# A change to a kernel

A Trainium2 kernel in raw Bass. Each change is traced through the code before it is run; then its result is given, and at the end why.

## The inputs

From the reference program:

~~~python
kernel_name = 'mk_vit_tower_d1_tok_img768_r4_e5d518'
~~~

The reference program's inputs, by name, type and shape:

~~~text
x: float32 [16, 2, 128, 128]
L0_tok_proj_w: float32 [192, 512]
L0_tok_proj_b: float32 [192]
L0_tok_pos_emb: float32 [1, 64, 192]
L0_attn_in_proj_w: float32 [768, 192]
L0_attn_conv_w: float32 [384, 1, 4]
L0_attn_conv_b: float32 [384]
L0_attn_x_proj_w: float32 [80, 384]
L0_attn_dt_proj_w: float32 [384, 48]
L0_attn_dt_proj_b: float32 [384]
L0_attn_A_log: float32 [384, 16]
L0_attn_D: float32 [384]
L0_attn_out_proj_w: float32 [192, 384]
L0_attn_alpha: float32 [384]
L0_attn_feature_gating: float32 [384]
L0_ffn_gate_w: float32 [8, 192]
L0_ffn_w1: float32 [8, 512, 192]
L0_ffn_w2: float32 [8, 192, 512]
L0_ffn_w3: float32 [8, 512, 192]
L0_ffn_ws1: float32 [512, 192]
L0_ffn_ws2: float32 [192, 512]
L0_ffn_ws3: float32 [512, 192]
~~~

## The kernel

This version passes the check below. Parts that the changes do not touch are left out, as marked.

~~~python
import numpy as np
import concourse.bass as bass
import concourse.mybir as mybir
from concourse.alu_op_type import AluOpType as ALU
from contextlib import ExitStack
F32 = mybir.dt.float32
F32R = mybir.dt.float32r
I32 = mybir.dt.int32
U32 = mybir.dt.uint32
ACT = mybir.ActivationFunctionType
AX = mybir.AxisListType
B, C_IN, IMG, PATCH = 16, 2, 128, 16
S = (IMG // PATCH) ** 2
D = 192
DA, DB = 128, D - 128
PD = C_IN * PATCH * PATCH
PK = PD // 128
T = B * S
TT = T // 128
G = 2
GT = T // G
GB = B // G
TPG = TT // G
I = 384
IC = I // 128
N = 16
R = 48
K = 4
NQ = 4
NB = N // NQ
PAIRS = TPG // 2
SLICES = NB * PAIRS
UNIT = 2 * NQ * 128
UNITS = G * IC * SLICES
ROW_B, ROW_C, XP = 64, 96, 112
SLOTS, DBUF = 4, 3
STAGED = 3
POOL_SLICES = 5
E = 8
HID = 512
HC = HID // 128
SLOT_TILES = (2 * T + E * 127) // 128
TILES = TT + SLOT_TILES
ROW = 2 * DA + 4
FIRST_EXPERT, WEIGHT, TOKEN = 2 * DA, 2 * DA + 1, 2 * DA + 3
EPS = 1e-5
PARAMS = K + 1 + 1 + N + 1 + 1 + 1
P_CW, P_CB, P_DTB, P_A, P_D, P_ALPHA, P_FG = 0, K, K + 1, K + 2, K + 2 + N, K + 3 + N, K + 4 + N
def program(nc, xT_d, projT_d, projb_d, pos_d, inT_d, par_d, xpT_d, dtT_d, outT_d, gateT_d, w13T_d, w2T_d, out_d):
    ctx = ExitStack()
    with ctx:
        def sb(name, shape, dt=F32):
            return ctx.enter_context(nc.sbuf_tensor(name, shape, dt))
        def sem(name):
            return ctx.enter_context(nc.semaphore(name))
        c_d = nc.dram_tensor("c_scratch", [G, NB, TPG, NQ, 128], F32).ap()
        rows_d = nc.dram_tensor("rows_scratch", [SLOT_TILES * 128, ROW], F32).ap()
# ... lines 58 to 78 left out
        LATE = 37376
# ... lines 80 to 103 left out
        ysb = place("ysb", [128, 2, D])
# ... lines 105 to 118 left out
        ident = sb("ident", [128, 128])
        ones = sb("ones", [128, 128])
        before = sb("before", [128, 128])
# ... lines 122 to 126 left out
        h0 = sb("h0", [128, TT, D])
        xn = sb("xn", [128, TT, ROW])
# ... lines 129 to 132 left out
        xnT = sb("xnT", [128, 2, T])
# ... lines 134 to 136 left out
        lg = place("lg", [128, TT, E + 2])
        sc = place("sc", [128, TT, E + 2])
        red = place("red", [128, 4, TT])
# ... lines 140 to 150 left out
        posf = place("posf", [128, 2, TT])
        pos_i = place("pos_i", [128, 2, TT], I32)
# ... lines 153 to 169 left out
        ps = ctx.enter_context(nc.psum_tensor("ps", [128, 8, 512], F32))
# ... lines 171 to 179 left out
        low_ok = sem("low_ok")
# ... lines 181 to 188 left out
        rstd_ok = sem("rstd_ok")
        xn_ok = sem("xn_ok")
        ends_ok = sem("ends_ok")
        xn_tr = sem("xn_tr")
        xnT_ok = sem("xnT_ok")
        in_mm = sem("in_mm")
        pads_ok = sem("pads_ok")
# ... lines 196 to 224 left out
        yT_ok = sem("yT_ok")
# ... lines 226 to 233 left out
        lg_ok = sem("lg_ok")
        top_ok = sem("top_ok")
# ... lines 236 to 239 left out
        pos_ok = sem("pos_ok")
# ... lines 241 to 244 left out
        x_high_ok = sem("x_high_ok")
        x_low_ok = sem("x_low_ok")
# ... lines 247 to 251 left out
        hT_ok = sem("hT_ok")
        down_mm = sem("down_mm")
        ysb_ok = sem("ysb_ok")
        y_st = [sem(f"y_st{r}") for r in range(2)]
        info_ld = sem("info_ld")
        slots_ok = sem("slots_ok")
        token_ok = sem("token_ok")
# ... lines 259 to 261 left out
        def pair_bank(p):
            return ps[:, 2 * p + 1, 0:2 * D].rearrange("p (q d) -> p q d", q=2)
        def with_output_bank(t):
            return ps[:, FBANK, 0:D] if t < TPG else pair_bank((t - TPG) // 2)[:, t % 2, :]
        ORDER = [(0, 0), (0, 1), (0, 2), (1, 0), (1, 1), (1, 2), (0, 3), (0, 4), (0, 5), (1, 3), (1, 4), (1, 5)]
        PROJ_BANK = [4, 5, 6, 7, 4, 5, 5, 6, 7, 7, 7, 7]
        YBANK, FBANK = 6, 7
# ... lines 269 to 277 left out
        sum_v = out_d.rearrange("(s p) d -> s p d", p=128)
        HALVES = [(0, 0), (0, 1), (8, 0), (1, 0), (2, 0), (2, 1), (3, 0), (3, 1), (4, 1), (1, 1), (4, 0), (5, 0),
                  (5, 1), (6, 0), (6, 1), (7, 0), (7, 1), (8, 1)]
        IN_SCAN, BY_POOL = 2, 5
        ENDS = [v for v in range(len(HALVES)) if HALVES[v][1]]
        def converted_at(s):
            first = CONVERTED + 2 * (s - FIRST_STEP)
            return range(first, min(first + 2, len(HALVES)))
        def low_at(s):
            first = BY_POOL + 1 + 2 * (s - FIRST_STEP)
            return range(first, min(first + 2, len(HALVES)))
        def high_part(act, v):
            e, half = HALVES[v]
            act.wait_ge(raw_ld[v], 16 * (1 + half))
            if half == 0:
                act.activation(w13[:, e, 0, :], w13_raw[e][:, 0, :], ACT.Copy).then_inc(high_ok, 1)
                return
            slot = ENDS.index(v) % STAGED
            if ENDS.index(v) >= STAGED:
                act.wait_ge(low_ok, ENDS[ENDS.index(v) - STAGED] + 1)
            act.activation(ends_high[DB:, slot, :], w13_raw[e][DB:, 1, :], ACT.Copy)
            act.activation(w13[0:DB, e, 2, :], w13_raw[e][0:DB, 1, :], ACT.Copy).then_inc(high_ok, 1)
        def low_part(eng, v):
            e, half = HALVES[v]
            eng.wait_ge(high_ok, v + 1)
            wait(eng, low_ok, v)
            rows, high = (slice(DB, 128), ends_high[DB:, ENDS.index(v) % STAGED, :].bitcast(F32)) if half else (
                slice(0, 128), w13[:, e, 0, :].bitcast(F32))
            eng.tensor_tensor(w13[rows, e, 1 + half, :], w13_raw[e][rows, half, :], high,
                              ALU.subtract).then_inc(low_ok, 1)
        def wait(eng, signal, count):
            if not isinstance(count, int) or count > 0:
                eng.wait_ge(signal, count)
        def early_x(s):
            if s < 2:
                return ps[:, YBANK:FBANK + 1, 128 * s:128 * (s + 1)]
            return xnT[:, :, 128 * s:128 * (s + 1)]
        block = ctx.enter_context(nc.Block())
        FIRST_STEP, CONVERTED = 2, 10
        LOOP_START = TT + 5
        assert (TILES - 2 - LOOP_START) % 2 == 0
        def stage_loop(eng, parts, between):
            def step(s, r, ends):
                for lag, part in parts:
                    if not ends or 0 <= s + lag < TILES:
                        part(s + lag, (r + lag) % 2)
            for s in range(FIRST_STEP, LOOP_START):
                between(s)
                step(s, s % 2, True)
            with eng.Fori(0, (TILES - 2 - LOOP_START) // 2) as j:
                for s in range(LOOP_START, LOOP_START + 2):
                    step(j * 2 + s, s % 2, False)
            for s in range(TILES - 2, TILES + 1):
                step(s, s % 2, True)
        @block.sync
        def _(sp):
# ... lines 334 to 368 left out
            LAST = UNITS - SLICES
# ... lines 370 to 407 left out
            load_half(17)
            sp.wait_ge(cs_ok, UNITS - 2)
            for e in range(5, E + 1):
                load_w2(e)
            def load_rows(n, r):
                wait(sp, xs_tr, n - 1)
                sp.dma_start(xs[:, r, :], rows_v[n][:, 0:2 * DA]).then_inc(xs_ld[r], 16)
            def store_shared(n):
                sp.wait_ge(ysb_ok, n + 1)
                sp.dma_start(sum_v[n], ysb[:, n % 2, :]).then_inc(y_st[n % 2], 16)
            EARLY = TT // 2 + 1
            for n in range(EARLY):
                store_shared(n)
            sp.wait_ge(scat_st, 16 * 2 * TT)
            for n in range(2):
                load_rows(n, n)
            sp.dma_start(info[:, :, :], rows_v[:, :, 2 * DA:].rearrange("s p d -> p s d")).then_inc(info_ld, 16)
            for n in range(EARLY, TT - 1):
                store_shared(n)
            for n in range(2, 4):
                load_rows(n, n % 2)
            store_shared(TT - 1)
            load_rows(4, 0)
            with sp.Fori(0, (SLOT_TILES - 5) // 2) as j:
                for n in range(5, 7):
                    load_rows(j * 2 + n, n % 2)
            sp.wait_ge(sum_st, 16 * SLOT_TILES)
        def inverse_deviation(pool, chain, n):
            pool.wait_ge(aggr_ok, n + 1)
            sl = slice(TPG * (n % G), TPG * (n % G) + TPG)
            if n == G:
                pool.tensor_scalar(negmean[:, :], mv[:, sl, 0], -1.0, None, ALU.mult)
            chain(pool.tensor_scalar(veps[:, sl], mv[:, sl, 1], EPS, 1.0, ALU.add, ALU.mult))
            pool.tensor_tensor(rstd[:, sl], veps[:, sl], neghalf[:, :], ALU.pow).then_inc(rstd_ok, 1)
# ... lines 442 to 455 left out
        def _(pool):
            link = [0]
            def chain(ins):
                link[0] += 1
                ins.then_inc(pool_c, 1)
                pool.wait_ge(pool_c, link[0])
# ... lines 462 to 485 left out
            for n in range(UNITS):
# ... lines 487 to 493 left out
                if n == 42:
                    inverse_deviation(pool, chain, G)
            pool.wait_ge(cs_ok, UNITS)
            for v in range(IN_SCAN, BY_POOL):
                low_part(pool, v)
            pool.wait_ge(low_ok, BY_POOL)
            inverse_deviation(pool, chain, G + 1)
            pool.wait_ge(pos_ok, 1)
            for t in range(TT):
                for k in range(2):
                    pool.indirect_dma_start(
                        out=rows_d, out_offset=bass.IndirectOffsetOnAxis(ap=pos_i[:, k, t:t + 1], axis=0),
                        in_=xn[:, t, :], in_offset=None).then_inc(scat_st, 16)
            def add_result(n, s, r):
                pool.tensor_copy(token_r[:, r:r + 1], token[:, n]).then_inc(token_ok, 1)
                pool.wait_ge(ysb_ok, s + 1)
                wait(pool, sum_st, s * 16 + 16 * -TT)
                pool.wait_ge(token_ok, s + (1 - TT))
                pool.sem_inc(add_start, 1)
                pool.indirect_dma_start(
                    out=out_d, out_offset=bass.IndirectOffsetOnAxis(ap=token_r[:, r:r + 1], axis=0),
                    in_=ysb[:, r, :], in_offset=None, compute_op=ALU.add).then_inc(sum_st, 16)
            pool.wait_ge(slots_ok, 1)
            for r in range(2):
                pool.wait_ge(y_st[r], 16 * TT // 2)
            add_result(slice(0, 1), TT, 0)
            with pool.Fori(0, SLOT_TILES // 2) as j:
                for n in range(1, 3):
                    add_result(bass.ds(j * 2 + n, 1), j * 2 + (n + TT), n % 2)
        def transposed_to_sbuf(act, n):
            g = n % G
            act.wait_ge(xn_tr, n + 1)
            banks, end = ((2, 3), DB) if n < G else ((4 if n > G else YBANK, FBANK), 128)
            act.activation(xnT[:, 0, g * GT:(g + 1) * GT], ps[:, banks[0], :], ACT.Copy).then_inc(xnT_ok, 1)
            if n <= G:
                act.activation(xnT[0:end, 1, g * GT:(g + 1) * GT], ps[0:end, banks[1], :], ACT.Copy).then_inc(xnT_ok, 1)
            if n >= G:
                act.wait_ge(xnT_ok, 2 * (n + 1))
        @block.scalar
        def _(act):
            link = [0]
            def chain(ins):
                link[0] += 1
                ins.then_inc(act_c, 1)
                act.wait_ge(act_c, link[0])
# ... lines 539 to 610 left out
            def y_transposed(z):
                act.wait_ge(nsum_mm, SLICES * (z + 1))
                if z >= 2:
                    act.wait_ge(ysum_mm, z - 1)
                act.activation(yT(z), summed_banks(z), ACT.Copy).then_inc(yT_ok, 1)
# ... lines 616 to 681 left out
            for t in range(TPG):
                last = act.activation(xn[:, t, 0:D], xn[:, t, 0:D], ACT.Copy, scale=rstd[:, t:t + 1]).then_inc(xn_ok, 1)
            act.wait_ge(xn_ok, TPG * (G + 1))
            act.activation(xn[:, 0:TPG, D:2 * DA], xn[:, 0:TPG, DA:D], ACT.Copy).then_inc(ends_ok, 1)
            for v in (3, 4):
                high_part(act, v)
            transposed_to_sbuf(act, G)
            def x_high(s, r):
                wait(act, up_c, s - 1)
                if isinstance(s, int) and s < TT:
                    source = early_x(s)
                else:
                    act.wait_ge(xs_tr, s + (1 - TT))
                    source = ps[:, 4, 0:256].rearrange("p (k n) -> p k n", k=2)
                act.activation(xs_high[:, r, :, :], source, ACT.Copy).then_inc(x_high_ok, 1)
            def silu(s, r):
                act.wait_ge(up_a, s + 1)
                wait(act, hm_ok, s - 1)
                act.activation(sa[:, r, :], ps[:, r, :], ACT.Silu).then_inc(sa_ok, 1)
            def h_copy(s, r):
                act.wait_ge(hm_tr, s + 1)
                act.activation(hT[:, r, :, :], ps[:, 5, :].rearrange("p (c n) -> p c n", c=HC),
                               ACT.Copy).then_inc(hT_ok, 1)
            def between(s):
                for v in converted_at(s):
                    high_part(act, v)
            x_high(0, 0)
            x_high(1, 1)
            act.preload_act_table_set("silu_and_others")
            for v in (5, 6):
                high_part(act, v)
            act.wait_ge(dbu_mm, UNITS)
            y_transposed(G * IC - 1)
            high_part(act, 7)
            silu(0, 0)
            high_part(act, 8)
            x_high(2, 0)
            silu(1, 1)
            high_part(act, 9)
            h_copy(0, 0)
            transposed_to_sbuf(act, G + 1)
            x_high(3, 1)
            act.preload_act_table_set("natural_log_exp_and_others")
            act.wait_ge(lmax_ok, 1)
            act.activation(sc[:, :, :], lg[:, :, :], ACT.Exp).then_inc(lexp_ok, 1)
            silu(2, 0)
            h_copy(1, 1)
            stage_loop(act, [(1, silu), (2, x_high), (0, h_copy)], between)
        @block.vector
        def _(dve):
            link = [0]
            def chain(ins):
                link[0] += 1
                ins.then_inc(dve_c, 1)
                dve.wait_ge(dve_c, link[0])
# ... lines 737 to 755 left out
            def normed(n):
                dve.wait_ge(rstd_ok, n + 1)
                for t in range(TPG * (n % G), TPG * (n % G) + TPG):
                    dve.tensor_scalar(xn[:, t, 0:D], h0[:, t, :], mv[:, t, 0:1], rstd[:, t:t + 1],
                                      ALU.subtract, ALU.mult).then_inc(xn_ok, 1)
                if n >= G:
                    dve.wait_ge(xn_ok, TPG * (n + 1))
                    tiles = slice(TPG * (n % G), TPG * (n % G) + TPG)
                    dve.tensor_copy(xn[:, tiles, D:2 * DA], xn[:, tiles, DA:D]).then_inc(ends_ok, 1)
            dve.memset(hp[:, :, :, :, 0:K - 1].rearrange("p g i b s -> p (g i b) s"), 0.0).then_inc(pads_ok, 1)
            dve.wait_ge(ld_pos, 48)
            chain(dve.tensor_tensor(posb[:, :], posb[:, :], projb[:, :], ALU.add))
# ... lines 768 to 828 left out
            def gated_sum(z):
                g, i = z // IC, z % IC
                dve.wait_ge(ysum_mm, z + 1)
                dve.wait_ge(gate_ok, g + 1)
                dve.tensor_tensor(sg[:, g, i, :], ps[:, YBANK, :], sg[:, g, i, :], ALU.mult).then_inc(y_ok, 1)
# ... lines 834 to 859 left out
            def second_rows():
                for p in range(2):
                    pair_with_output(p)
                for t in range(TPG, TT):
                    dve.wait_ge(h1_ok, TPG + (t - TPG) // 2 + 1)
                    last = dve.bn_stats(stats[:, t, :], h0[:, t, :])
                chain(last)
                for t in range(TPG, TT):
                    last = dve.bn_aggr(mv[:, t, :], stats[:, t, :])
                last.then_inc(aggr_ok, 1)
            def read_logits(g):
                dve.wait_ge(lg_mm, g + 1)
                tiles = slice(TPG * g, TPG * (g + 1))
                dve.tensor_copy(lg[:, tiles, 0:E], ps[:, 4, 0:TPG * E].rearrange("p (t e) -> p t e", t=TPG)
                                ).then_inc(lg_ok, 1)
            def largest(g):
                dve.wait_ge(lg_ok, g + 1)
                for t in range(TPG * g, TPG * (g + 1)):
                    last = dve.max(m8[:, t, :], lg[:, t, 0:E])
                last.then_inc(top_ok, 1)
            def largest_at(g):
                dve.wait_ge(top_ok, g + 1)
                for t in range(TPG * g, TPG * (g + 1)):
                    last = dve.max_index(ix[:, t, :], m8[:, t, :], lg[:, t, 0:E])
                chain(last)
            def shifted_logits():
                chain(dve.tensor_copy(lg[:, :, E:E + 2], m8[:, :, 0:2]))
                dve.tensor_tensor(lg[:, :, :], lg[:, :, :], m8[:, :, 0:1].to_broadcast([128, TT, E + 2]),
                                  ALU.subtract).then_inc(lmax_ok, 1)
            def one_hots():
                chain(dve.tensor_copy(ixf[:, :, :], ix[:, :, 0:2].rearrange("p t k -> p k t")))
                chain(dve.tensor_tensor(
                    hot[:, :, :, :].rearrange("p k t e -> p (k t) e"),
                    iota[:, 0:E].unsqueeze(1).to_broadcast([128, 2 * TT, E]),
                    ixf[:, :, :].rearrange("p k t -> p (k t)").unsqueeze(2).to_broadcast([128, 2 * TT, E]),
                    ALU.is_equal))
                chain(dve.tensor_tensor(msum[:, :, 1:].rearrange("p e t -> p t e"), hot[:, 0, :, :], hot[:, 1, :, :],
                                        ALU.add))
                dve.tensor_tensor_scan(mcum[:, :, :].rearrange("p e t -> p (e t)"),
                                       same_expert[:, :, :].rearrange("p e t -> p (e t)"),
                                       msum[:, :, :].rearrange("p e t -> p (e t)"), 0.0,
                                       ALU.mult, ALU.add).then_inc(mcum_ok, 1)
            def token_weights():
                dve.wait_ge(lexp_ok, 1)
                chain(dve.tensor_reduce(red[:, 1, :], sc[:, :, 0:E], AX.X, ALU.add))
                chain(dve.reciprocal(red[:, 1, :], red[:, 1, :]))
                chain(dve.tensor_tensor(sc[:, :, E:E + 2], sc[:, :, E:E + 2],
                                        red[:, 1, :].unsqueeze(2).to_broadcast([128, TT, 2]), ALU.mult))
                chain(dve.tensor_tensor(red[:, 2, :], sc[:, :, E], sc[:, :, E + 1], ALU.add))
                chain(dve.tensor_scalar(red[:, 2, :], red[:, 2, :], 1e-20, None, ALU.add))
                chain(dve.reciprocal(red[:, 2, :], red[:, 2, :]))
                dve.wait_ge(ids_ok, 1)
                dve.tensor_copy(xn[:, :, FIRST_EXPERT], ixf[:, 0, :])
                chain(dve.tensor_tensor(xn[:, :, WEIGHT:WEIGHT + 2], sc[:, :, E:E + 2],
                                        red[:, 2, :].unsqueeze(2).to_broadcast([128, TT, 2]), ALU.mult))
            def tile_counts():
                dve.wait_ge(rank_mm, 1)
                ranks = ps[:, 4, 0:E * (TT + 1)].rearrange("p (e t) -> p e t", e=E)
                dve.tensor_copy(rank[:, :, :], ranks[:, :, 0:TT].rearrange("p e t -> p t e"))
                chain(dve.tensor_copy(cnt[:, :], ranks[:, :, TT]))
                gt_v = gt[:, :].rearrange("p (e k) -> p e k", k=TT)
                chain(dve.tensor_tensor(gt_v, cnt[:, :].unsqueeze(2).to_broadcast([128, E, TT]),
                                        steps[:, :].unsqueeze(1).to_broadcast([128, E, TT]), ALU.is_gt))
                chain(dve.tensor_reduce(ntile[:, :], gt_v, AX.X, ALU.add))
                chain(dve.tensor_tensor_scan(tend[:, :], ones[:, 0:E], ntile[:, :], 0.0, ALU.mult, ALU.add))
                chain(dve.tensor_tensor(base[:, :], tend[:, :], ntile[:, :], ALU.subtract))
            def slots():
                chain(dve.tensor_scalar(base[:, :], base[:, :], 128.0, None, ALU.mult))
                chain(dve.tensor_tensor(rank[:, :, :], rank[:, :, :],
                                        base[:, :].unsqueeze(1).to_broadcast([128, TT, E]), ALU.add))
                for k in range(2):
                    last = dve.tensor_tensor(hot[:, k, :, :], hot[:, k, :, :], rank[:, :, :], ALU.mult)
                chain(last)
                chain(dve.tensor_reduce(posf[:, :, :], hot[:, :, :, :], AX.X, ALU.add))
                dve.tensor_copy(pos_i[:, :, :], posf[:, :, :]).then_inc(pos_ok, 1)
            def tile_experts():
                chain(dve.tensor_tensor(tcmp[:, :, :], iota[:, :].unsqueeze(2).to_broadcast([128, SLOT_TILES, E]),
                                        tend[:, :].unsqueeze(1).to_broadcast([128, SLOT_TILES, E]), ALU.is_ge))
                chain(dve.tensor_reduce(tef[:, :], tcmp[:, :, :], AX.X, ALU.add))
                chain(dve.tensor_scalar(tef[:, :], tef[:, :], float(E - 1), None, ALU.min))
                dve.tensor_copy(te[:, :], tef[:, :]).then_inc(te_ok, 1)
            def slot_weights():
                dve.wait_ge(info_ld, 16)
                dve.tensor_copy(token[:, :], info[:, :, TOKEN - 2 * DA])
                for k, same in enumerate((ALU.is_equal, ALU.not_equal)):
                    last = dve.tensor_tensor(chosen[:, k, :], info[:, :, FIRST_EXPERT - 2 * DA], tef[:, :], same)
                chain(last)
                for k in range(2):
                    last = dve.tensor_tensor(chosen[:, k, :], chosen[:, k, :], info[:, :, WEIGHT + k - 2 * DA],
                                             ALU.mult)
                chain(last)
                dve.tensor_tensor(weight[:, :], chosen[:, 0, :], chosen[:, 1, :], ALU.add).then_inc(slots_ok, 1)
                dve.wait_ge(slots_ok, 1)
                for r in range(2):
                    dve.wait_ge(y_st[r], 16 * TT // 2)
            def x_low(s, r):
                dve.wait_ge(x_high_ok, s + 1)
                if isinstance(s, int) and s < TT:
                    source = early_x(s)
                else:
                    source = ps[:, 4, 0:256].rearrange("p (k n) -> p k n", k=2)
                dve.tensor_tensor(xs_low[:, r, :, :], source, xs_high[:, r, :, :].bitcast(F32),
                                  ALU.subtract).then_inc(x_low_ok, 1)
            def gated(s, r):
                dve.wait_ge(up_c, s + 1)
                dve.wait_ge(sa_ok, s + 1)
                dve.tensor_tensor(hm[:, r, :], ps[:, 2 + r, :], sa[:, r, :], ALU.mult).then_inc(hm_ok, 1)
            def result(s, r):
                dve.wait_ge(down_mm, s + 1)
                if isinstance(s, int) and s < TT:
                    wait(dve, y_st[r], 16 * (s // 2))
                    dve.tensor_tensor(ysb[:, r, :], ps[:, 6 + r, 0:D], h0[:, s, :], ALU.add).then_inc(ysb_ok, 1)
                    return
                if not isinstance(s, int) or s >= TT + 2:
                    dve.wait_ge(sum_st, s * 16 + -16 * (TT + 1))
                n = slice(s - TT, s - TT + 1) if isinstance(s, int) else bass.ds(s + -TT, 1)
                dve.tensor_tensor(ysb[:, r, :], ps[:, 6 + r, 0:D], weight[:, n].to_broadcast([128, D]),
                                  ALU.mult).then_inc(ysb_ok, 1)
            def between(s):
                if s == FIRST_STEP + 1:
                    tile_experts()
                if s == TT + 1:
                    slot_weights()
                for v in low_at(s):
                    low_part(dve, v)
            read_logits(0)
            dve.wait_ge(cs_ok, UNITS - 1)
            dve.wait_ge(x_high_ok, 2)
            x_low(0, 0)
            x_low(1, 1)
            largest(0)
            largest_at(0)
            gated_sum(G * IC - 1)
            second_rows()
            gated(0, 0)
            x_low(2, 0)
            normed(G + 1)
            dve.wait_ge(xn_tr, G + 2)
            dve.tensor_copy(xnT[:, 1, GT:T], ps[:, FBANK, :]).then_inc(xnT_ok, 1)
            gated(1, 1)
            low_part(dve, BY_POOL)
            read_logits(1)
            largest(1)
            dve.wait_ge(top_ok, G)
            largest_at(1)
            shifted_logits()
            one_hots()
            token_weights()
            tile_counts()
            slots()
            x_low(3, 1)
            result(0, 0)
            gated(2, 0)
            stage_loop(dve, [(1, gated), (2, x_low), (-1, result)], between)
        @block.tensor
        def _(pe):
            def transposes(n):
                g = n % G
                if n < G:
                    banks, end = (2, 3), DB
                else:
                    banks, end = (4 if n > G else YBANK, FBANK), 128
                if n == 1:
                    pe.wait_ge(xnT_ok, 2)
                if n == G:
                    pe.wait_ge(y_ok, G * IC - 1)
                if n == G + 1:
                    pe.wait_ge(lg_ok, 1)
                for q in range(TPG):
                    pe.wait_ge(xn_ok, TPG * n + q + 1)
                    pe.transpose(ps[:, banks[0], 128 * q:128 * (q + 1)], xn[:, TPG * g + q, 0:DA], ident[:, :])
                if n >= G:
                    pe.wait_ge(ends_ok, n - G + 1)
                for q in range(TPG):
                    last = pe.transpose(ps[0:end, banks[1], 128 * q:128 * (q + 1)], xn[:, TPG * g + q, DA:DA + end],
                                        ident[:, :])
                last.then_inc(xn_tr, 1)
            pe.wait_ge(ld_proj, 16)
            for t in range(TT):
# ... lines 1039 to 1049 left out
            PROJ_FREE = {4: 1, 5: 2, 6: 6, 7: 3, 8: 4, 10: 10, 11: 11}
# ... lines 1051 to 1136 left out
            def summed(n):
                z, s = n // SLICES, n % SLICES
                pe.wait_ge(cs_ok, n + 1)
                if s == 0:
                    if z >= 2:
                        pe.wait_ge(yT_ok, z - 1)
                    else:
                        pe.wait_ge(uT_ok, 1) if z == 0 else pe.wait_ge(hidden_ok, 2 * IC + 1)
                for q in range(2):
                    t = 2 * (s % PAIRS) + q
                    for c in range(NQ):
                        at_state = (q * NQ + c) * 128
                        last = pe.matmul(summed_banks(z)[:, 128 * t:128 * (t + 1)],
                                         states[:, n % SLOTS, at_state:at_state + 128], ident[:, :],
                                         start=(s == 0 and q == 0 and c == 0), stop=True, is_transpose=True,
                                         skip_group_check=True)
                last.then_inc(nsum_mm, 1)
            def skip(z):
                g, i = z // IC, z % IC
                if z:
                    pe.wait_ge(y_ok, z)
                else:
                    pe.wait_ge(hidden_ok, 2 * IC + 2)
                if z == G * IC - 1:
                    pe.wait_ge(x_low_ok, 2)
                pe.matmul(ps[:, YBANK, :], diagD[:, i, :], hid[g][:, i, :], start=True, stop=True)
            def sum_after_skip(z):
                pe.wait_ge(yT_ok, z + 1)
                for q in range(TPG):
                    last = pe.matmul(ps[:, YBANK, 128 * q:128 * (q + 1)], yT(z)[:, 128 * q:128 * (q + 1)], ident[:, :],
                                     start=False, stop=True, is_transpose=True, skip_group_check=True)
                last.then_inc(ysum_mm, 1)
# ... lines 1169 to 1178 left out
            def pair_output(p, chunks):
                pe.wait_ge(y_ok, IC + chunks[-1] + 1)
                pe.wait_ge(scan_ok, UNITS - 1 + p)
                for q in range(2):
                    t = 2 * p + q
                    for i in chunks:
                        last = pe.matmul(with_output_bank(TPG + t), sg[:, 1, i, 128 * t:128 * (t + 1)], outT[:, i, :],
                                         start=(q == 0 and i == 0), stop=True, skip_group_check=True)
                if chunks[-1] == IC - 1:
                    last.then_inc(op_mm, 1)
            LAG = SLOTS - 1
# ... lines 1190 to 1210 left out
                    skip(n // SLICES - 1)
                    sum_after_skip(n // SLICES - 1)
            def logits(g):
                pe.wait_ge(xnT_ok, 2 * (G + g + 1))
                for t in range(TPG * g, TPG * (g + 1)):
                    o = ps[:, 4, (t - TPG * g) * E:(t - TPG * g + 1) * E]
                    pe.matmul(o, xnT[:, 0, 128 * t:128 * (t + 1)], gateTa[:, :], start=True, stop=False)
                    last = pe.matmul(o, xnT[0:DB, 1, 128 * t:128 * (t + 1)], gateTb[:, :], start=False, stop=True)
                last.then_inc(lg_mm, 1)
# ... lines 1220 to 1226 left out
            def expert(weights, s):
                if isinstance(s, int) and s < TT:
                    return weights[:, 0]
                n = slice(s - TT, s - TT + 1) if isinstance(s, int) else bass.ds(s + -TT, 1)
                return weights[:, 1:E + 1][:, pe.value_load(te[0:1, n], min_val=0, max_val=E - 1)]
# ... lines 1232 to 1241 left out
            def up_first(s, r, we):
                pe.wait_ge(x_low_ok, s + 1)
                wait(pe, hm_ok, s - 1)
                up_half(s, r, we, 0).then_inc(up_a, 1)
            def up_second(s, r, we):
                up_half(s, r, we, 1).then_inc(up_c, 1)
            def up(s, r):
                we = expert(w13, s)
                up_first(s, r, we)
                up_second(s, r, we)
            def h_transposes(s, r):
                pe.wait_ge(hm_ok, s + 1)
                wait(pe, hT_ok, s)
                for c in range(HC):
                    last = pe.transpose(ps[:, 5, 128 * c:128 * (c + 1)], hm[:, r, 128 * c:128 * (c + 1)], ident[:, :])
                last.then_inc(hm_tr, 1)
            def down(s, r):
                we = expert(w2, s)
                pe.wait_ge(hT_ok, s + 1)
                if isinstance(s, int) and s == 1:
                    pe.wait_ge(xnT_ok, 2 * (G + 2))
                wait(pe, ysb_ok, s - 1)
                for c in range(HC):
                    last = pe.matmul(ps[:, 6 + r, 0:D], hT[:, r, c, :], we[:, c * D:(c + 1) * D],
                                     start=(c == 0), stop=(c == HC - 1))
                last.then_inc(down_mm, 1)
            def ranks():
                pe.wait_ge(mcum_ok, 1)
                pe.wait_ge(consts_ok, 3)
                o = ps[:, 4, 0:E * (TT + 1)]
                pe.matmul(o, ones[:, :], mcum[:, :, :].rearrange("p e t -> p (e t)"), start=True, stop=True)
                pe.matmul(o.rearrange("p (e t) -> p e t", e=E)[:, :, 0:TT], before[:, :], msum[:, :, 1:],
                          start=False, stop=True, skip_group_check=True).then_inc(rank_mm, 1)
            def between(s):
                if s == TT - 1:
                    pe.wait_ge(te_ok, 1)
                    pe.wait_ge(ld_w2, 16 * E)
                    pe.wait_ge(low_ok, len(HALVES))
            shared = w13[:, 0]
            transposes(G)
            summed(UNITS - 3)
            logits(0)
            pair_output(0, range(IC - 1))
            summed(UNITS - 2)
            pair_output(1, range(IC - 1))
            skip(G * IC - 1)
            summed(UNITS - 1)
            sum_after_skip(G * IC - 1)
            pe.wait_ge(ld_w2s, 16)
            pe.wait_ge(low_ok, IN_SCAN)
            up_first(0, 0, shared)
            for p in range(2):
                pair_output(p, range(IC - 1, IC))
            up_second(0, 0, shared)
            pe.wait_ge(h1_ok, TPG + 2)
            up(1, 1)
            h_transposes(0, 0)
            transposes(G + 1)
            down(0, 0)
            logits(1)
            up_first(2, 0, shared)
            h_transposes(1, 1)
            ranks()
            up_second(2, 0, shared)
            stage_loop(pe, [(1, up), (2, x_transposes), (0, h_transposes), (-1, down)], between)
_ARRAYS = ("xT", "projT", "projb", "pos", "inT", "params", "xpT", "dtT", "outT", "gateT", "w13T", "w2T")
def kernel(x, L0_tok_proj_w, L0_tok_proj_b, L0_tok_pos_emb, L0_attn_in_proj_w, L0_attn_conv_w, L0_attn_conv_b,
           L0_attn_x_proj_w, L0_attn_dt_proj_w, L0_attn_dt_proj_b, L0_attn_A_log, L0_attn_D, L0_attn_out_proj_w,
           L0_attn_alpha, L0_attn_feature_gating, L0_ffn_gate_w, L0_ffn_w1, L0_ffn_w2, L0_ffn_w3,
           L0_ffn_ws1, L0_ffn_ws2, L0_ffn_ws3):
    import concourse.bacc as bacc
    from concourse.bass_utils import run_bass_kernel_spmd
    a = np.asarray
    col = lambda v: a(v).reshape(I, 1)
    side = IMG // PATCH
    w1 = np.concatenate([a(L0_ffn_ws1)[None], a(L0_ffn_w1)]).transpose(0, 2, 1)
    w3 = np.concatenate([a(L0_ffn_ws3)[None], a(L0_ffn_w3)]).transpose(0, 2, 1)
    xp = a(L0_attn_x_proj_w)
    laid = {
        "xT": (a(x).reshape(B, C_IN, side, PATCH, side, PATCH).transpose(0, 1, 2, 4, 3, 5)
               .reshape(T, PD).T),
        "projT": a(L0_tok_proj_w).T,
        "projb": a(L0_tok_proj_b),
        "pos": a(L0_tok_pos_emb)[0],
        "inT": a(L0_attn_in_proj_w).T,
        "params": np.concatenate([a(L0_attn_conv_w)[:, 0], col(L0_attn_conv_b), col(L0_attn_dt_proj_b),
                                  a(L0_attn_A_log), col(L0_attn_D), col(L0_attn_alpha),
                                  col(L0_attn_feature_gating)], axis=1),
        "xpT": np.concatenate([xp[0:R], np.zeros((ROW_B - R, I)), xp[R:R + N], np.zeros((ROW_C - ROW_B - N, I)),
                               xp[R + N:]]).astype(np.float32).T,
        "dtT": a(L0_attn_dt_proj_w).T,
        "outT": a(L0_attn_out_proj_w).T,
        "gateT": a(L0_ffn_gate_w).T,
        "w13T": np.concatenate([w1, w3], axis=2),
        "w2T": np.concatenate([a(L0_ffn_ws2)[None], a(L0_ffn_w2)]).transpose(0, 2, 1),
    }
    laid = {n: np.ascontiguousarray(v) for n, v in laid.items()}
    nc = bacc.Bacc("TRN2", target_bir_lowering=False, num_devices=1)
    args = [nc.dram_tensor("in_" + n, laid[n].shape, F32, kind="ExternalInput").ap() for n in _ARRAYS]
    out = nc.dram_tensor("out", (T + 128, D), F32, kind="ExternalOutput").ap()
    program(nc, *args, out)
    r = run_bass_kernel_spmd(nc, [{"in_" + n: v for n, v in laid.items()}], core_ids=[0])
    return r.results[0]["out"][0:T].reshape(B, S, D)
~~~

## The check

Each version is built for the chip and then run in the instruction-level simulator with its race detector on. The run must end, and the outputs must be finite and agree with the reference within bounds. A version can fail by a data race, a semaphore race, a deadlock, NaN or inf, wrong values, a read of memory that it has not written, or a refusal by the build. The simulator fills memory that was never written with NaN and refuses most reads of bytes that still belong to an earlier tile.

## Change 1, to the kernel above

~~~diff
--- before.py
+++ after.py
@@ -189,6 +189,7 @@
         rstd_ok = sem("rstd_ok")
         xn_ok = sem("xn_ok")
         ends_ok = sem("ends_ok")
+        tail_x = [sem(f"tail_x{p}") for p in range(2)]
         xn_tr = sem("xn_tr")
         xnT_ok = sem("xnT_ok")
         in_mm = sem("in_mm")
@@ -284,7 +285,7 @@
             first = CONVERTED + 2 * (s - FIRST_STEP)
             return range(first, min(first + 2, len(HALVES)))
         def low_at(s):
-            first = BY_POOL + 1 + 2 * (s - FIRST_STEP)
+            first = BY_POOL + 2 + 2 * (s - FIRST_STEP)
             return range(first, min(first + 2, len(HALVES)))
         def high_part(act, v):
             e, half = HALVES[v]
@@ -308,12 +309,17 @@
         def wait(eng, signal, count):
             if not isinstance(count, int) or count > 0:
                 eng.wait_ge(signal, count)
+        def pair_x_bank(p):
+            return FBANK if p else 4
+        def pair_x(p):
+            return (xnT[:, :, GT + 256 * p:GT + 256 * (p + 1)],
+                    ps[:, pair_x_bank(p), :].rearrange("p (k n) -> p k n", k=2))
         def early_x(s):
             if s < 2:
                 return ps[:, YBANK:FBANK + 1, 128 * s:128 * (s + 1)]
             return xnT[:, :, 128 * s:128 * (s + 1)]
         block = ctx.enter_context(nc.Block())
-        FIRST_STEP, CONVERTED = 2, 10
+        FIRST_STEP, CONVERTED = 1, 10
         LOOP_START = TT + 5
         assert (TILES - 2 - LOOP_START) % 2 == 0
         def stage_loop(eng, parts, between):
@@ -415,18 +421,16 @@
             def store_shared(n):
                 sp.wait_ge(ysb_ok, n + 1)
                 sp.dma_start(sum_v[n], ysb[:, n % 2, :]).then_inc(y_st[n % 2], 16)
-            EARLY = TT // 2 + 1
+            EARLY = TT - 2
             for n in range(EARLY):
                 store_shared(n)
             sp.wait_ge(scat_st, 16 * 2 * TT)
             for n in range(2):
                 load_rows(n, n)
             sp.dma_start(info[:, :, :], rows_v[:, :, 2 * DA:].rearrange("s p d -> p s d")).then_inc(info_ld, 16)
-            for n in range(EARLY, TT - 1):
+            for n in range(EARLY, TT):
                 store_shared(n)
-            for n in range(2, 4):
-                load_rows(n, n % 2)
-            store_shared(TT - 1)
+                load_rows(n - EARLY + 2, n % 2)
             load_rows(4, 0)
             with sp.Fori(0, (SLOT_TILES - 5) // 2) as j:
                 for n in range(5, 7):
@@ -498,6 +502,9 @@
                 low_part(pool, v)
             pool.wait_ge(low_ok, BY_POOL)
             inverse_deviation(pool, chain, G + 1)
+            pool.wait_ge(xn_ok, TPG * (G + 2))
+            low_part(pool, BY_POOL + 1)
+            pool.wait_ge(low_ok, BY_POOL + 2)
             pool.wait_ge(pos_ok, 1)
             for t in range(TT):
                 for k in range(2):
@@ -523,10 +530,9 @@
         def transposed_to_sbuf(act, n):
             g = n % G
             act.wait_ge(xn_tr, n + 1)
-            banks, end = ((2, 3), DB) if n < G else ((4 if n > G else YBANK, FBANK), 128)
+            banks, end = ((2, 3), DB) if n < G else ((YBANK, FBANK), 128)
             act.activation(xnT[:, 0, g * GT:(g + 1) * GT], ps[:, banks[0], :], ACT.Copy).then_inc(xnT_ok, 1)
-            if n <= G:
-                act.activation(xnT[0:end, 1, g * GT:(g + 1) * GT], ps[0:end, banks[1], :], ACT.Copy).then_inc(xnT_ok, 1)
+            act.activation(xnT[0:end, 1, g * GT:(g + 1) * GT], ps[0:end, banks[1], :], ACT.Copy).then_inc(xnT_ok, 1)
             if n >= G:
                 act.wait_ge(xnT_ok, 2 * (n + 1))
         @block.scalar
@@ -685,7 +691,8 @@
             act.activation(xn[:, 0:TPG, D:2 * DA], xn[:, 0:TPG, DA:D], ACT.Copy).then_inc(ends_ok, 1)
             for v in (3, 4):
                 high_part(act, v)
-            transposed_to_sbuf(act, G)
+            act.preload_act_table_set("silu_and_others")
+            high_part(act, 5)
             def x_high(s, r):
                 wait(act, up_c, s - 1)
                 if isinstance(s, int) and s < TT:
@@ -705,27 +712,27 @@
             def between(s):
                 for v in converted_at(s):
                     high_part(act, v)
+            act.wait_ge(xn_tr, G + 1)
             x_high(0, 0)
             x_high(1, 1)
-            act.preload_act_table_set("silu_and_others")
-            for v in (5, 6):
-                high_part(act, v)
+            transposed_to_sbuf(act, G)
+            high_part(act, 6)
             act.wait_ge(dbu_mm, UNITS)
             y_transposed(G * IC - 1)
-            high_part(act, 7)
+            for v in (7, 8):
+                high_part(act, v)
             silu(0, 0)
-            high_part(act, 8)
-            x_high(2, 0)
-            silu(1, 1)
+            act.wait_ge(xn_tr, G + 2)
+            out, x = pair_x(0)
+            act.activation(out, x, ACT.Copy).then_inc(tail_x[0], 1)
             high_part(act, 9)
-            h_copy(0, 0)
-            transposed_to_sbuf(act, G + 1)
-            x_high(3, 1)
             act.preload_act_table_set("natural_log_exp_and_others")
             act.wait_ge(lmax_ok, 1)
             act.activation(sc[:, :, :], lg[:, :, :], ACT.Exp).then_inc(lexp_ok, 1)
-            silu(2, 0)
-            h_copy(1, 1)
+            x_high(2, 0)
+            silu(1, 1)
+            act.wait_ge(tail_x[1], 1)
+            h_copy(0, 0)
             stage_loop(act, [(1, silu), (2, x_high), (0, h_copy)], between)
         @block.vector
         def _(dve):
@@ -758,10 +765,6 @@
                 for t in range(TPG * (n % G), TPG * (n % G) + TPG):
                     dve.tensor_scalar(xn[:, t, 0:D], h0[:, t, :], mv[:, t, 0:1], rstd[:, t:t + 1],
                                       ALU.subtract, ALU.mult).then_inc(xn_ok, 1)
-                if n >= G:
-                    dve.wait_ge(xn_ok, TPG * (n + 1))
-                    tiles = slice(TPG * (n % G), TPG * (n % G) + TPG)
-                    dve.tensor_copy(xn[:, tiles, D:2 * DA], xn[:, tiles, DA:D]).then_inc(ends_ok, 1)
             dve.memset(hp[:, :, :, :, 0:K - 1].rearrange("p g i b s -> p (g i b) s"), 0.0).then_inc(pads_ok, 1)
             dve.wait_ge(ld_pos, 48)
             chain(dve.tensor_tensor(posb[:, :], posb[:, :], projb[:, :], ALU.add))
@@ -870,7 +873,7 @@
             def read_logits(g):
                 dve.wait_ge(lg_mm, g + 1)
                 tiles = slice(TPG * g, TPG * (g + 1))
-                dve.tensor_copy(lg[:, tiles, 0:E], ps[:, 4, 0:TPG * E].rearrange("p (t e) -> p t e", t=TPG)
+                dve.tensor_copy(lg[:, tiles, 0:E], ps[:, 5 - g, 0:TPG * E].rearrange("p (t e) -> p t e", t=TPG)
                                 ).then_inc(lg_ok, 1)
             def largest(g):
                 dve.wait_ge(lg_ok, g + 1)
@@ -902,16 +905,13 @@
             def token_weights():
                 dve.wait_ge(lexp_ok, 1)
                 chain(dve.tensor_reduce(red[:, 1, :], sc[:, :, 0:E], AX.X, ALU.add))
-                chain(dve.reciprocal(red[:, 1, :], red[:, 1, :]))
-                chain(dve.tensor_tensor(sc[:, :, E:E + 2], sc[:, :, E:E + 2],
-                                        red[:, 1, :].unsqueeze(2).to_broadcast([128, TT, 2]), ALU.mult))
-                chain(dve.tensor_tensor(red[:, 2, :], sc[:, :, E], sc[:, :, E + 1], ALU.add))
-                chain(dve.tensor_scalar(red[:, 2, :], red[:, 2, :], 1e-20, None, ALU.add))
+                chain(dve.scalar_tensor_tensor(red[:, 2, :], red[:, 1, :], 1e-20, sc[:, :, E], ALU.mult, ALU.add))
+                chain(dve.tensor_tensor(red[:, 2, :], red[:, 2, :], sc[:, :, E + 1], ALU.add))
                 chain(dve.reciprocal(red[:, 2, :], red[:, 2, :]))
                 dve.wait_ge(ids_ok, 1)
                 dve.tensor_copy(xn[:, :, FIRST_EXPERT], ixf[:, 0, :])
-                chain(dve.tensor_tensor(xn[:, :, WEIGHT:WEIGHT + 2], sc[:, :, E:E + 2],
-                                        red[:, 2, :].unsqueeze(2).to_broadcast([128, TT, 2]), ALU.mult))
+                dve.tensor_tensor(xn[:, :, WEIGHT:WEIGHT + 2], sc[:, :, E:E + 2],
+                                  red[:, 2, :].unsqueeze(2).to_broadcast([128, TT, 2]), ALU.mult).then_inc(pos_ok, 1)
             def tile_counts():
                 dve.wait_ge(rank_mm, 1)
                 ranks = ps[:, 4, 0:E * (TT + 1)].rearrange("p (e t) -> p e t", e=E)
@@ -931,7 +931,7 @@
                     last = dve.tensor_tensor(hot[:, k, :, :], hot[:, k, :, :], rank[:, :, :], ALU.mult)
                 chain(last)
                 chain(dve.tensor_reduce(posf[:, :, :], hot[:, :, :, :], AX.X, ALU.add))
-                dve.tensor_copy(pos_i[:, :, :], posf[:, :, :]).then_inc(pos_ok, 1)
+                chain(dve.tensor_copy(pos_i[:, :, :], posf[:, :, :]))
             def tile_experts():
                 chain(dve.tensor_tensor(tcmp[:, :, :], iota[:, :].unsqueeze(2).to_broadcast([128, SLOT_TILES, E]),
                                         tend[:, :].unsqueeze(1).to_broadcast([128, SLOT_TILES, E]), ALU.is_ge))
@@ -976,63 +976,66 @@
                 dve.tensor_tensor(ysb[:, r, :], ps[:, 6 + r, 0:D], weight[:, n].to_broadcast([128, D]),
                                   ALU.mult).then_inc(ysb_ok, 1)
             def between(s):
-                if s == FIRST_STEP + 1:
+                if s == 2:
                     tile_experts()
                 if s == TT + 1:
                     slot_weights()
                 for v in low_at(s):
                     low_part(dve, v)
-            read_logits(0)
             dve.wait_ge(cs_ok, UNITS - 1)
             dve.wait_ge(x_high_ok, 2)
             x_low(0, 0)
             x_low(1, 1)
+            gated_sum(G * IC - 1)
+            second_rows()
+            low_part(dve, BY_POOL)
+            normed(G + 1)
+            dve.wait_ge(xn_tr, G + 3)
+            out, x = pair_x(1)
+            dve.tensor_copy(out, x).then_inc(tail_x[1], 1)
+            read_logits(0)
             largest(0)
             largest_at(0)
-            gated_sum(G * IC - 1)
-            second_rows()
-            gated(0, 0)
-            x_low(2, 0)
-            normed(G + 1)
-            dve.wait_ge(xn_tr, G + 2)
-            dve.tensor_copy(xnT[:, 1, GT:T], ps[:, FBANK, :]).then_inc(xnT_ok, 1)
-            gated(1, 1)
-            low_part(dve, BY_POOL)
             read_logits(1)
             largest(1)
-            dve.wait_ge(top_ok, G)
             largest_at(1)
             shifted_logits()
             one_hots()
-            token_weights()
+            gated(0, 0)
             tile_counts()
             slots()
-            x_low(3, 1)
-            result(0, 0)
-            gated(2, 0)
+            token_weights()
+            x_low(2, 0)
+            gated(1, 1)
             stage_loop(dve, [(1, gated), (2, x_low), (-1, result)], between)
         @block.tensor
         def _(pe):
             def transposes(n):
                 g = n % G
-                if n < G:
-                    banks, end = (2, 3), DB
-                else:
-                    banks, end = (4 if n > G else YBANK, FBANK), 128
+                banks, end = ((2, 3), DB) if n < G else ((YBANK, FBANK), 128)
                 if n == 1:
                     pe.wait_ge(xnT_ok, 2)
                 if n == G:
                     pe.wait_ge(y_ok, G * IC - 1)
-                if n == G + 1:
-                    pe.wait_ge(lg_ok, 1)
                 for q in range(TPG):
                     pe.wait_ge(xn_ok, TPG * n + q + 1)
                     pe.transpose(ps[:, banks[0], 128 * q:128 * (q + 1)], xn[:, TPG * g + q, 0:DA], ident[:, :])
                 if n >= G:
-                    pe.wait_ge(ends_ok, n - G + 1)
+                    pe.wait_ge(ends_ok, 1)
                 for q in range(TPG):
-                    last = pe.transpose(ps[0:end, banks[1], 128 * q:128 * (q + 1)], xn[:, TPG * g + q, DA:DA + end],
-                                        ident[:, :])
+                    last = pe.transpose(ps[0:end, banks[1], 128 * q:128 * (q + 1)],
+                                        xn[:, TPG * g + q, DA:DA + end], ident[:, :])
+                last.then_inc(xn_tr, 1)
+            def last_transposes(p):
+                out = ps[:, pair_x_bank(p), :].rearrange("p (k q n) -> p k q n", k=2, q=2)
+                for q in range(2):
+                    t = TPG + 2 * p + q
+                    pe.wait_ge(xn_ok, G * TPG + t + 1)
+                    pe.transpose(out[:, 0, q, :], xn[:, t, 0:DA], ident[:, :])
+                pe.wait_ge(ends_ok, p + 2)
+                for q in range(2):
+                    t = TPG + 2 * p + q
+                    last = pe.transpose(out[:, 1, q, :], xn[:, t, DA:2 * DA], ident[:, :])
                 last.then_inc(xn_tr, 1)
             pe.wait_ge(ld_proj, 16)
             for t in range(TT):
@@ -1211,9 +1214,13 @@
                     skip(n // SLICES - 1)
                     sum_after_skip(n // SLICES - 1)
             def logits(g):
-                pe.wait_ge(xnT_ok, 2 * (G + g + 1))
+                if g == 0:
+                    pe.wait_ge(xnT_ok, 2 * (G + 1))
+                    pe.wait_ge(yT_ok, G * IC)
                 for t in range(TPG * g, TPG * (g + 1)):
-                    o = ps[:, 4, (t - TPG * g) * E:(t - TPG * g + 1) * E]
+                    if g and t % 2 == 0:
+                        pe.wait_ge(tail_x[(t - TPG) // 2], 1)
+                    o = ps[:, 5 - g, (t - TPG * g) * E:(t - TPG * g + 1) * E]
                     pe.matmul(o, xnT[:, 0, 128 * t:128 * (t + 1)], gateTa[:, :], start=True, stop=False)
                     last = pe.matmul(o, xnT[0:DB, 1, 128 * t:128 * (t + 1)], gateTb[:, :], start=False, stop=True)
                 last.then_inc(lg_mm, 1)
@@ -1258,8 +1265,6 @@
             def down(s, r):
                 we = expert(w2, s)
                 pe.wait_ge(hT_ok, s + 1)
-                if isinstance(s, int) and s == 1:
-                    pe.wait_ge(xnT_ok, 2 * (G + 2))
                 wait(pe, ysb_ok, s - 1)
                 for c in range(HC):
                     last = pe.matmul(ps[:, 6 + r, 0:D], hT[:, r, c, :], we[:, c * D:(c + 1) * D],
@@ -1280,29 +1285,28 @@
             shared = w13[:, 0]
             transposes(G)
             summed(UNITS - 3)
-            logits(0)
-            pair_output(0, range(IC - 1))
             summed(UNITS - 2)
-            pair_output(1, range(IC - 1))
             skip(G * IC - 1)
             summed(UNITS - 1)
+            pair_output(0, range(IC - 1))
             sum_after_skip(G * IC - 1)
+            pair_output(1, range(IC - 1))
+            for p in range(2):
+                pair_output(p, range(IC - 1, IC))
             pe.wait_ge(ld_w2s, 16)
             pe.wait_ge(low_ok, IN_SCAN)
             up_first(0, 0, shared)
+            logits(0)
             for p in range(2):
-                pair_output(p, range(IC - 1, IC))
+                last_transposes(p)
+            logits(1)
             up_second(0, 0, shared)
             pe.wait_ge(h1_ok, TPG + 2)
-            up(1, 1)
+            up_first(1, 1, shared)
+            ranks()
+            up_second(1, 1, shared)
+            pe.wait_ge(lg_ok, 1)
             h_transposes(0, 0)
-            transposes(G + 1)
-            down(0, 0)
-            logits(1)
-            up_first(2, 0, shared)
-            h_transposes(1, 1)
-            ranks()
-            up_second(2, 0, shared)
             stage_loop(pe, [(1, up), (2, x_transposes), (0, h_transposes), (-1, down)], between)
 _ARRAYS = ("xT", "projT", "projb", "pos", "inT", "params", "xpT", "dtT", "outT", "gateT", "w13T", "w2T")
 def kernel(x, L0_tok_proj_w, L0_tok_proj_b, L0_tok_pos_emb, L0_attn_in_proj_w, L0_attn_conv_w, L0_attn_conv_b,
~~~

### Trace

1. Hunks in order.
- Semaphores: adds `tail_x[0..1]`.
- `low_at`: base becomes `BY_POOL + 2`, while `FIRST_STEP` goes 2 to 1.
- New `pair_x_bank` (4 and 7) and `pair_x` (two tiles of xnT beside a PSUM bank).
- Sync queue: `EARLY` becomes 6; the stores and `load_rows` interleave.
- Pool: a wait `xn_ok` >= 16, `low_part(pool, 6)`, a wait on `low_ok`.
- `transposed_to_sbuf`: only banks 6 and 7 for n = G.
- Scalar: new order of `x_high`, `transposed_to_sbuf(G)`, `high_part`, a copy of pair 0, the table preloads.
- `normed`: loses its block for `n >= G` (wait, copy to columns D:2*DA, increment of `ends_ok`).
- `read_logits`: bank 5 - g.
- `token_weights`: new algebra, now increments `pos_ok`; `slots` no longer does.
- Vector tail: new order, pair 1 copied with `tail_x[1]`.
- PE: `transposes` waits `ends_ok` 1, new `last_transposes(p)`, `logits` in banks 5 and 4, `down` loses a wait, new tail order.

2. Constants: TT = 8, G = 2, TPG = 4, IC = 3, SLICES = 8, UNITS = 48, HALVES has 18 entries. FBANK = 7, YBANK = 6.

3. Does `low_part` keep its chain of 18? Pool does v = 2, 3, 4; the vector engine does 5 (`low_part(dve, BY_POOL)`); Pool does 6; `low_at(1)` gives 7 and 8, `low_at(2)` gives 9 and 10, and so on to 17. Each waits `low_ok` >= v, so the increments are serial. For v = 6, `high_ok` >= 7 is met by `high_part(act, 6)` right after `transposed_to_sbuf(act, G)`. The numbering agrees.

4. Are the sync loads renumbered rightly? With EARLY = 6, n = 6 stores 6 then loads 2, n = 7 stores 7 then loads 3, parities 0 and 1. `load_rows(4, 0)` follows. Consistent.

5. Does the opening of the tail advance? PE `transposes(G)` waits `xn_ok` 9 to 12 and `ends_ok` 1. The scalar loop adds four to `xn_ok`, then `act.activation(xn[:, 0:TPG, D:2 * DA], ...).then_inc(ends_ok, 1)` makes `ends_ok` 1. `xn_tr` becomes 3, which meets `act.wait_ge(xn_tr, G + 1)`. `x_high(0)`, `x_high(1)` read banks 6 and 7; `x_low(0)`, `x_low(1)` follow on the vector engine. `skip(5)` waits `x_low_ok` 2 before it writes bank 6, and `y_ok` 5. This part moves.

6. Is bank 7 free for `last_transposes(1)`? Its readers were `x_high`, `x_low` and the second copy of `transposed_to_sbuf(G)`. `skip` waited `x_low_ok` 2, which follows `x_high_ok` 2, and `logits(0)` waits `xnT_ok` 6, which includes that second copy. PE meets those waits before reaching the transpose. Bank 5 for `logits(0)` is guarded by `pe.wait_ge(yT_ok, G * IC)`; which banks `summed_banks` names is left out.

7. `sum_after_skip(5)` waits `yT_ok` 6; `y_transposed(5)` waits `nsum_mm` 48, given by `summed(47)` ahead of it on PE. The first `pair_output(0)` needs `y_ok` 5, already reached; the last chunk needs `y_ok` 6, from `gated_sum(5)` after `ysum_mm` 6. `second_rows` then feeds `aggr_ok`, Pool runs `inverse_deviation(G + 1)`, and `normed(3)` raises `xn_ok` to 13 through 16. No cycle here, as far as the printed lines go; `pair_with_output` is left out.

8. Now `last_transposes(0)`. It waits `xn_ok` 8 + 4 + 1 = 13 and 14, writes bank 4 with columns 0:128, and then meets `pe.wait_ge(ends_ok, p + 2)`, that is 2. For p = 1 it is 3. Who raises `ends_ok` to 2 and 3?

9. List the increments. The scalar one of step 5 gives 1. The other in the old text was inside `normed`: `dve.tensor_copy(xn[:, tiles, D:2 * DA], xn[:, tiles, DA:D]).then_inc(ends_ok, 1)`, run once for n = G + 1, and the diff removes it. Added lines that increment anything name `tail_x`, `xnT_ok`, `pos_ok` and `xn_tr`; none names `ends_ok`. The Pool addition is a wait on `xn_ok` >= 16 followed directly by `low_part(pool, BY_POOL + 1)`, whose increment is `low_ok`; there is no copy between them.

10. Could an unprinted line supply it? All changed lines are in the diff, and the hunk offsets add up (+1, +6, +4, +7, +6), so nothing added is hidden. In the old text the waits were `n - G + 1` = 1 and 2, matched exactly by the two visible increments. An extra unchanged increment ahead of those waits would have let them pass before the columns were copied, which the passing version's race check would not allow; and two more would now be needed. The semaphore therefore stays at 1.

11. Follow the consequence. PE stops inside `last_transposes(0)` at `ends_ok` >= 2, so `xn_tr` stays 3. The scalar engine does `silu(0, 0)` (`up_a` 1 was given by `up_first(0)`) and then stops at `act.wait_ge(xn_tr, G + 2)`, value 4. The vector engine stops after `normed(G + 1)` at `dve.wait_ge(xn_tr, G + 3)`, value 5. Pool completes `low_part` 6 and stops at `pos_ok` >= 1, which `token_weights` on the vector engine would give. The sync queue waits `ysb_ok` 1. Every engine is stopped. The Trainium skill's page "Debugging Trainium Hangs" gives an unsatisfiable set of semaphore waits as a usual cause of a kernel-level hang.

12. A second consequence lies behind it: columns D:2*DA of xn for tiles 4 to 7 now have no printed writer, and `last_transposes` reads `xn[:, t, DA:2 * DA]` while the scatter reads whole rows. The wait on `ends_ok` stands before the first such read, so execution does not get there.

13. Remaining places, briefly. The new weights are e / (e1 + e2 + 1e-20·sum), the same quotient as before. `pos_ok` is now incremented after `slots` in vector order, with `pos_i` chained. `scalar_tensor_tensor` takes an immediate and two SBUF inputs from partition 0. `tail_x` signals are separate per pair. None of these fails earlier.

14. Weighing: the stop at `ends_ok` >= 2 holds on every schedule and comes before any read of the uncopied columns. No earlier race shows in the printed lines. The forecast is a hang, with PE waiting on `ends_ok` and the other engines behind it.

Verdict before the run: it deadlocks (chance of passing: 3 in 100).

### Result

The version failed with a data race.

~~~text
PsumBankConflict: PSUM bank conflict (core 0): DVE READ(ps) and the earlier Activation READ(ps) both use PSUM bank 6, partitions 0-31, and nothing orders them: the earlier instruction is Activation instruction #282 and engine DVE is only synchronized with Activation instructions through #281.
Prior Instruction I-965 : ACT Activation wait:S[xn_tr]>=3 out=[dt.float32@xnT_set:[[2048, 128], [1, 512]]] in=[dt.float32@ps_set+3072:[[4096, 128], [1, 512]], 0, 1, 0] func=ActivationFunctionType.Copy  update:S[xnT_ok]++1
Current Instruction I-1530 : DVE TensorTensor wait:S[x_high_ok]>=1 out=[dt.float32r@xs_low_78_set:[[512, 128], [1, 256]]] in=[dt.float32@ps_set+3072:[[4096, 128], [512, 2], [1, 128]], dt.float32@xs_high_57_set:[[512, 128], [1, 256]]] op=AluOpType.subtract  update:S[x_low_ok]++1
~~~

## Trying a fix

The DVE `x_low(0)` and the Activation first copy of `transposed_to_sbuf(act, G)` both read bank 6. The change moved that copy behind `x_high(1, 1)`, so `x_high_ok` >= 2 orders DVE only through #281, not #282; `skip`, waiting `x_low_ok` 2, could overwrite bank 6 too. DVE must wait `xnT_ok` 6 before `x_low`: one place covers both readers and `skip`. Two stops remain behind this. Nobody raises `ends_ok` to 2 and 3 (steps 8 to 11): Pool's bare `xn_ok` wait is where the copies belong. And `EARLY` 6 puts `store_shared(5)`, needing `down(5)`, before `load_rows(0, 0)`; PE runs `x_transposes(8)`, which likely waits for that load, before `down(5)` in step 6. Only five stores may precede it.

~~~diff
--- before.py
+++ after.py
@@ -422,5 +422,5 @@
                 sp.wait_ge(ysb_ok, n + 1)
                 sp.dma_start(sum_v[n], ysb[:, n % 2, :]).then_inc(y_st[n % 2], 16)
-            EARLY = TT - 2
+            EARLY = TT - 3
             for n in range(EARLY):
                 store_shared(n)
@@ -429,7 +429,8 @@
                 load_rows(n, n)
             sp.dma_start(info[:, :, :], rows_v[:, :, 2 * DA:].rearrange("s p d -> p s d")).then_inc(info_ld, 16)
-            for n in range(EARLY, TT):
+            store_shared(EARLY)
+            for n in range(EARLY + 1, TT):
                 store_shared(n)
-                load_rows(n - EARLY + 2, n % 2)
+                load_rows(n - EARLY + 1, n % 2)
             load_rows(4, 0)
             with sp.Fori(0, (SLOT_TILES - 5) // 2) as j:
@@ -503,5 +504,8 @@
             pool.wait_ge(low_ok, BY_POOL)
             inverse_deviation(pool, chain, G + 1)
-            pool.wait_ge(xn_ok, TPG * (G + 2))
+            for p in range(2):
+                pool.wait_ge(xn_ok, TPG * (G + 1) + 2 * (p + 1))
+                tiles = slice(TPG + 2 * p, TPG + 2 * p + 2)
+                pool.tensor_copy(xn[:, tiles, D:2 * DA], xn[:, tiles, DA:D]).then_inc(ends_ok, 1)
             low_part(pool, BY_POOL + 1)
             pool.wait_ge(low_ok, BY_POOL + 2)
@@ -985,4 +989,5 @@
             dve.wait_ge(cs_ok, UNITS - 1)
             dve.wait_ge(x_high_ok, 2)
+            dve.wait_ge(xnT_ok, 2 * (G + 1))
             x_low(0, 0)
             x_low(1, 1)
~~~

`xnT_ok` 6 needs only `xn_tr` 3, so the new DVE wait adds no cycle, and `x_low_ok` then carries the order to `skip`. The Pool copies raise `ends_ok` to 2 and 3 in order, and the scatter follows them through PE and `pos_ok`. Five stores precede the first loads, with parities kept. The remaining risk lies in the reordered tail: unprinted bank users or overlaid buffers may show another race. Chance of passing: 77 in 100.

The patched version passed the check.

The run confirms the patched whole in the simulator, not on a chip: the bank conflict is gone and the run ends. The wait cures the fault, giving up `x_low(0, 0)` overlapping the scalar copies. The copies to columns D:2*DA could also stand in `normed`, with one increment of `ends_ok` for each pair of tiles. "Only five stores may precede it" rests on `x_transposes`, which is left out; the changed `EARLY` was not tested alone, so that stop is not proven.

## Why change 1 failed

The rule that decides the case is in the Trainium skill's PSUM page: two engines on one bank and quadrant need an order, reads against reads included. In the kernel before the change `transposed_to_sbuf(act, G)` preceded both `x_high` calls, so the vector engine's wait for the second `x_high` covered the copies as well.

The second fault falls under another rule: a wait for a count is met only if that many increments come. `last_transposes` asked for two more than the code gave.

A chip could be harmed by the first fault: that page measures ScalarE and VectorE reads colliding with `PSUM_COLLISION` and mostly wrong data. Whether the two reads overlap in time depends on when `cs_ok` and `x_high_ok` release the vector engine; the printed lines do not rule it out.

The trace in hindsight. Step 5 asked only whether the tail advances, and that answer holds. It noted that "`x_low(0)`, `x_low(1)` follow on the vector engine" and closed with "This part moves", as if progress were enough. It did not set those reads against the scalar copies now issued behind `x_high(1, 1)`, nor did it notice that the `x_low_ok` 2 for which `skip` waits does not include the copies. Step 6 set only the second copy against a later PE write, in bank 7, so "No earlier race shows" in step 14 was false, and the verdict named the later fault in place of the race. Step 4 checked only numbers and parities: its "Consistent" did not ask whether `store_shared(5)` can finish ahead of `load_rows(0, 0)`, which it cannot if `x_transposes(8)` waits for that load.

Steps 8 and 9 hold: the missing `ends_ok` increments are a second fault behind the reported one. The failing version stopped before reaching it; the patched version supplies them from Pool, one for each pair of tiles.

To carry over. When a change moves a PSUM read behind the signalled reads of the same bank on its engine, recheck each other engine's wait that used to imply it, read against read included. Do this even where a later hang has already been found, because both faults can be present, as they were here.
